# A change to a kernel

A Trainium2 kernel in Tile. Each change is traced through the code before it is run; then its result is given, and at the end why.

## The inputs

From the reference program:

~~~python
kernel_name = 'mk_conv_attn_hybrid_d2_conv_nhwc256_8cb289'
~~~

The reference program's inputs, by name, type and shape:

~~~text
x: float32 [8, 32, 32, 256]
L0_conv_conv_w: float32 [3, 3, 256, 192]
L0_conv_conv_b: float32 [192]
L0_conv_qkv_w: float32 [256, 192]
L0_conv_qkv_b: float32 [192]
L0_conv_attn_w: float32 [64, 64]
L0_conv_attn_b: float32 [64]
L0_conv_key_rel_w: float32 [63, 8]
L0_conv_key_rel_h: float32 [63, 8]
L1_attn_W_q: float32 [256, 128]
L1_attn_W_k: float32 [256, 128]
L1_attn_W_v: float32 [256, 128]
L1_attn_W_o: float32 [128, 256]
L1_attn_b_o: float32 [256]
L1_ffn_Wr: float32 [256, 8]
L1_ffn_br: float32 [8]
L1_ffn_W1: float32 [8, 256, 512]
L1_ffn_b1: float32 [8, 512]
L1_ffn_W2: float32 [8, 512, 256]
L1_ffn_b2: float32 [8, 256]
L1_ffn_gamma: float32 [256]
L1_ffn_beta: float32 [256]
~~~

## The kernel

This version passes the check below. Parts that the changes do not touch are left out, as marked.

~~~python
import math
from collections import deque
from contextlib import ExitStack
import concourse.bass as bass
import concourse.tile as tile
from concourse import mybir
from concourse._compat import with_exitstack
from concourse.masks import make_identity
FP = mybir.dt.float32
FR = mybir.dt.float32r
I32 = mybir.dt.int32
AF = mybir.ActivationFunctionType
ALU = mybir.AluOpType
AX = mybir.AxisListType
PSUM = bass.MemoryType.PSUM
P = 128
B, HH, WW, C = 8, 32, 32, 256
S = HH * WW
NT = S // P
KC = C // P
NH, DH, DK = 8, 8, 64
HG = 4
NG = NH // HG
CO = C - DK
U = 128
E, F = 8, 512
NF = F // P
TOPK = 2
IB = 256
R_M, R_Y = 32, 96
NIB = IB // P
GSIZE = 8
# ... lines 33 to 59 left out
):
# ... lines 61 to 63 left out
    const = ctx.enter_context(tc.tile_pool(name="const", bufs=1))
# ... lines 65 to 69 left out
    ident = const.tile([P, P], FP, tag="ident", name="ident")
# ... lines 71 to 82 left out
        nc.scalar.activation(y, y, AF.Exp, scale=-0.5)
# ... lines 84 to 87 left out
    def layer_stats(pool, st, mv, n, eps):
        for i in range(n):
            nc.vector.bn_aggr(mv[:, i, :], st[:, i : i + 1, :])
        rsqrt(pool, mv[:, 0:n, 1], eps)
    with ExitStack() as ph:
# ... lines 93 to 99 stand in the diff
        def load_image(b):
            t = work.tile([P, NT, C], FP, tag="T", name="T", bufs=2)
            for g in range(2):
                nc.sync.dma_start(
                    out=t[:, 4 * g : 4 * g + 4, :], in_=xt[b, g * 512 : g * 512 + 512].rearrange("(p k) c -> p k c", k=4)
                )
# ... lines 106 to 124 stand in the diff
        rawc = rawc.rearrange("p (a b n) -> p b a n", a=3, b=3)
        convw = wp.tile([P, 6, 3 * KC, CO], FP, tag="convw", name="convw")
        cw = convw.rearrange("p j (a k) o -> p j a (k o)", k=KC)
        nc.scalar.mul(cw[:, 0], rawc[:, 0], 0.25)
# ... lines 129 to 148 left out
        for kc in range(KC):
# ... lines 150 to 156 left out
        kqb = wp.tile([P, 1], FP, tag="kqb", name="kqb")
        nc.vector.tensor_copy(kqb, pkb[:, 0:1])
        kqs = wp.tile([P, 1], FP, tag="kqs", name="kqs")
# ... lines 160 to 168 left out
        wqkv1 = wp.tile([P, 3, KC, U], FP, tag="wqkv1", name="wqkv1")
# ... lines 170 to 177 left out
        gavg = wp.tile([P, P // GSIZE, GSIZE], FP, tag="gavg", name="gavg")
# ... lines 179 to 181 left out
        gavg = gavg.rearrange("p g d -> p (g d)")
# ... lines 183 to 188 left out
        rel = []
        M = 2 * HH - 1
        for n, table in (("h", key_rel_h), ("w", key_rel_w)):
# ... lines 192 to 198 left out
            tab = pt_tile(f"tab{n}")
            base, bd = tab[:, 0:M], tab[:, 512 : 512 + M * HG]
            nc.vector.tensor_copy(base, pt[:, 0:M])
            if n == "w":
# ... lines 203 to 205 left out
                base = steps
# ... lines 207 to 215 left out
        bhs, bws = rel
        KM = wp.tile([P, NH, S], FR, tag="KM", name="KM")
# ... lines 218 to 231 left out
        KMb = KM.bitcast(FP)
# ... lines 233 to 235 left out
        vkh = vk[:, :, 0 : NH * (DH + 1)].rearrange("p j (h d) -> p j h d", d=DH + 1)
        nc.gpsimd.memset(vkh[:, :, :, DH : DH + 1], 1.0)
        kds = [drw.tile([2, DK, S], FP, tag=f"kd{i}", name=f"kd{i}") for i in range(2)]
        fds = [[drw.tile([96 * HG, S], FP, tag=f"fd{i}{g}", name=f"fd{i}{g}") for g in range(NG)] for i in range(2)]
        fys = [[drw.tile([2, P, S], FP, tag=f"fy{i}{g}", name=f"fy{i}{g}") for g in range(NG)] for i in range(2)]
# ... lines 241 to 247 left out
        class Fill:
# ... lines 249 to 256 left out
            def send(self, us):
                self.step()
                self.left += us
                while self.dense and self.left > 0:
                    cost = next(self.dense[0], None)
                    if cost is None:
                        self.dense.popleft()
                    else:
                        self.left -= cost
                        self.owed -= cost
                self.left = min(self.left, 0.0)
            def add(self, work, cost):
                self.dense.append(work)
                self.owed += cost
            def finish(self):
                while self.chains or self.dense:
                    self.send(1e9)
# ... lines 274 to 302 stand in the diff
            nc.vector.tensor_tensor(dm, dm, var, ALU.add)
# ... lines 304 to 339 stand in the diff
            kd = kds[b % 2]
# ... lines 341 to 347 stand in the diff
                        pv[:, j, :],
                        lhsT=base[kc][:, j * P : (j + 1) * P],
                        rhs=qkvw[:, kc, 2 * DK : 3 * DK],
# ... lines 351 to 364 stand in the diff
                [base[kc].rearrange("p (y q k) -> p k y q", q=NQ, k=4)[:, r] for kc in range(KC)] for r in range(4)
            )
            def inner(j, kc, q=slice(0, NQ)):
                return V[j][:, kc, NQ : NQ + HH * NQ].rearrange("p (y q) -> p y q", q=NQ)[:, :, q]
            def dve(out, a, f, b, op=ALU.add):
                nc.vector.scalar_tensor_tensor(out, a, f, b, ALU.mult, op)
            def pool(out, a, b, op):
                nc.gpsimd.tensor_tensor(out, a, b, op)
# ... lines 373 to 402 stand in the diff
                for i in range(4):
                    nc.sync.dma_start(
                        out=qs.bitcast(FP)[32 * i : 32 * i + 32, g],
                        in_=kqb_[DK + 32 * g : DK + 32 * g + 32, i // 2, :],
                    )
            fd = fds[b % 2]
            for g in range(NG):
                for c in range(2):
                    nc.sync.dma_start(
                        out=fd[g].rearrange("(l c p) s -> c p l s", c=2, p=32)[c, :, 0:2],
                        in_=kqb_[DK + 32 * g : DK + 32 * g + 32],
                    )
            for g in range(NG):
                nc.gpsimd.tensor_copy(
# ... lines 417 to 437 stand in the diff
                        rhs=src[:, :, i * 32 : (i + 1) * 32],
# ... lines 439 to 471 stand in the diff
            for i, j in enumerate(pair):
                for dy in range(3):
                    for kc in range(KC):
# ... lines 475 to 487 left out
            else:
# ... lines 489 to 498 left out
                else:
                    for k in range(4):
                        nc.vector.scalar_tensor_tensor(
                            Tg[:, k], sd[k % 2], float(2**k), Tg[:, k], ALU.mult, ALU.add
                        )
            yield 0.36
        class Unit:
# ... lines 506 to 512 stand in the diff
                    nc.sync.dma_start(out=self.Fb[0 : R_M + 64, a], in_=fd[:, :, cols])
                for l in range(2):
                    r = R_Y + 16 * l
                    for a in range(2):
                        nc.sync.dma_start(
# ... lines 518 to 554 stand in the diff
                        out=self.Fb[R_M : R_M + 33 : 32, :, h],
                        in_=mb.bitcast(FP)[h : 2 * HG : HG].unsqueeze(1).to_broadcast([2, 2, 512]),
                    )
            def weigh(self, j, hl):
                if j not in self.pts:
                    self.pts[j] = pt_tile("PT").rearrange("p (h s) -> p h s", h=HG)
                st = st_tile("st")
                nc.tensor.matmul(
                    st,
                    lhsT=KM[:, self.g * HG + hl, j * P : (j + 1) * P],
                    rhs=self.F[:, j // 4, hl, :],
                    start=True,
# ... lines 567 to 573 stand in the diff
                for hl in range(HG):
                    nc.tensor.matmul(
                        self.po[32 * hl : 32 * hl + 32, :],
                        lhsT=vk[:, j, (self.g * HG + hl) * (DH + 1) : (self.g * HG + hl) * (DH + 1) + 32],
                        rhs=pt[:, hl, :],
                        start=j == 0,
                        stop=j == NT - 1,
                    )
                if j == NT - 1:
# ... lines 583 to 589 stand in the diff
                        self.os[:, i : 512 : 4],
                        ident,
                    )
                pav = pa.rearrange("p (i h c) -> p i h c", i=4, h=HG)
                rc = work.tile([P, 4, HG, 1], FP, tag="rc", name="rc")
                nc.vector.reciprocal(rc, pav[:, :, :, DH : DH + 1])
                nc.vector.tensor_tensor(
                    at[:, self.half * 4 : self.half * 4 + 4, self.g * 32 : self.g * 32 + 32].rearrange(
                        "p i (h d) -> p i h d", d=DH
                    ),
                    pav[:, :, :, 0:DH],
                    rc.to_broadcast([P, 4, HG, DH]),
                    ALU.mult,
# ... lines 603 to 661 stand in the diff
                        pv[:, j, :],
                        lhsT=sec.nT[:, kc, t * P : (t + 1) * P],
                        rhs=wqkv1[:, 2, kc, :],
                        start=kc == 0,
                        stop=kc == KC - 1,
                    )
# ... lines 668 to 756 stand in the diff
                    self.turn()
            def turn(self):
                blk, i, pr = self.scored.pop(0)
                for c in range(2):
                    tp = st_tile("tp").rearrange("p (j t) -> p j t", j=4)
# ... lines 762 to 764 left out
                    dst = blk.pt[:, c * 4 : c * 4 + 4, i * P : (i + 1) * P]
# ... lines 766 to 773 left out
            def drain(self, ahead):
                while self.scored:
                    self.turn()
                    ahead(2)
                while self.turned:
                    self.turned.pop(0).finish()
# ... lines 780 to 830 stand in the diff
                            pa[:, i, :], lhsT=os[:, i * P : (i + 1) * P], rhs=wo, start=True, stop=True
                        )
                    for i in range(NIB):
# ... lines 834 to 837 left out
                for i in range(NIB):
                    it = ib * NIB + i
                    att.scores(blk, i, sec.qk[:, 0, it * P : (it + 1) * P], sec.qk[:, 1], blk.rs, 1.0 / math.sqrt(U))
# ... lines 841 to 847 stand in the diff
            layer_stats(work, sums.pop(b), mv2[:, b], NT, 1e-5)
            shift = work.tile([P, 2, NT], FP, tag="shift", name="shift")
            nc.vector.tensor_tensor(shift[:, 0, :], mv2[:, b, :, 0], mv2[:, b, :, 1], ALU.mult)
# ... lines 851 to 863 stand in the diff
            yield None
# ... lines 865 to 871 stand in the diff
                )
            nc.vector.tensor_copy(meanT[:, :, b], pmt[:, 0:KC])
            del T[b]
            yield None
        with tc.manual_schedule():
            nc.scalar.preload_act_table_set(LNEXP)
# ... lines 878 to 898 stand in the diff
    fw = ctx.enter_context(tc.tile_pool(name="fw", bufs=2))
    work = ctx.enter_context(tc.tile_pool(name="fwork", bufs=2))
    ps_t = ctx.enter_context(tc.tile_pool(name="ps_t", bufs=2, space=PSUM))
# ... lines 902 to 922 left out
        return small.tile(shape, FP, tag=name, name=name)
    plog = ps_t.tile([P, 512], FP, tag="t", name="plog")
    for kc in range(KC):
# ... lines 926 to 933 left out
        nc.scalar.activation(dst, d, AF.Exp, accum_out=s)
# ... lines 935 to 1007 left out
    def load_image(b):
        t = work.tile([P, NT, C], FP, tag="T2", name="T2")
        nc.sync.dma_start(out=t, in_=Td[b])
        return t
# ... lines 1012 to 1027 left out
    nxt = load_experts(0)
    tn = load_image(0)
    for b in range(B):
        ws, Tb = nxt, tn
        if b + 1 < B:
            tn = load_image(b + 1)
            nxt = load_experts(b + 1)
# ... lines 1035 to 1040 left out
        for kc in range(KC):
            for q in range(2):
                tp = ps_t.tile([P, 4, P], FP, tag="t", name="tp2")
                for j in range(4):
                    nc.tensor.transpose(tp[:, j, :], n2[:, q * 4 + j, kc * P : (kc + 1) * P], ident)
                dst = n2T[:, kc, q * 512 : (q + 1) * 512]
                src = tp.rearrange("p j t -> p (j t)")
# ... lines 1048 to 1052 left out
        for q in range(2):
# ... lines 1054 to 1069 left out
            st = work.tile([P, 4, 6], FP, tag="fst", name="fst")
            mv = work.tile([P, 4, 2], FP, tag="fmv", name="fmv")
# ... lines 1072 to 1124 left out
def kernel(**inputs):
# ... lines 1126 to 1132 left out
    for name in _INS:
        a = _np.ascontiguousarray(inputs[name])
        arrays[f"in_{name}_dram"] = a
        args.append(nc.dram_tensor(f"in_{name}_dram", a.shape, _mybir.dt.from_np(a.dtype), kind="ExternalInput").ap())
    for i, (shape, dtype) in enumerate(_OUTS):
        dt = _mybir.dt.from_np(_np.dtype(dtype))
        args.append(nc.dram_tensor(f"out_{i}_dram", shape, dt, kind="ExternalOutput").ap())
# ... lines 1140 to 1143 left out
~~~

## The check

Each version is built for the chip and then run in the instruction-level simulator with its race detector on. The run must end, and the outputs must be finite and agree with the reference within bounds. A version can fail by a data race, a semaphore race, a deadlock, NaN or inf, wrong values, a read of memory that it has not written, or a refusal by the build. The simulator fills memory that was never written with NaN and refuses most reads of bytes that still belong to an earlier tile. Tile gives a tile its slot at its first write; tiles of one tag take their slots in the order in which the code first writes them, while other ready work may be reordered; a deadlock over slots is found when the kernel is built.

## Change 1, to the kernel above

~~~diff
--- before.py
+++ after.py
@@ -93,7 +93,7 @@
         wp = ph.enter_context(tc.tile_pool(name="wp", bufs=1))
         work = ph.enter_context(tc.tile_pool(name="work", bufs=1))
         drw = ph.enter_context(tc.tile_pool(name="drw", bufs=1, space=bass.MemoryType.DRAM))
-        ps_lg = ph.enter_context(tc.tile_pool(name="ps_lg", bufs=2, space=PSUM))
+        ps_lg = ph.enter_context(tc.tile_pool(name="ps_lg", bufs=4, space=PSUM))
         ps_st = ph.enter_context(tc.tile_pool(name="ps_st", bufs=2, space=PSUM))
         ps_mi = ph.enter_context(tc.tile_pool(name="ps_mi", bufs=1, space=PSUM))
         ps_po = ph.enter_context(tc.tile_pool(name="ps_po", bufs=1, space=PSUM))
@@ -106,19 +106,21 @@
             return t
         T = {0: load_image(0)}
         def lg_tile(name):
-            return ps_lg.tile([P, 2, 512], FP, tag="lg", name=name)
+            return ps_lg.tile([P, 512], FP, tag="lg", name=name)
         def st_tile(name):
             return ps_st.tile([P, 512], FP, tag="st", name=name)
         def mi_tile(name):
             return ps_mi.tile([P, 512], FP, tag="mi", name=name)
         def pt_tile(name, dt=FP):
             return work.tile([P, 2048], dt, tag="pt", name=name, bufs=3)
-        def f_tile(name, dt=FR):
-            return work.tile([P, 2, HG, 512], dt, tag="F", name=name, bufs=3)
+        def f_tile(name, place, dt=FR):
+            return work.tile([P, 2, HG, 512], dt, tag=f"F{place}", name=name)
+        def b_tile(name, dt=FP):
+            return work.tile([P, S], dt, tag="b", name=name, bufs=3)
         qkvw = wp.tile([P, KC, 3 * DK], FP, tag="qkvw", name="qkvw")
         raww = pt_tile("raww")[:, 0 : KC * 3 * DK].rearrange("p (k o) -> p k o", k=KC)
         nc.scalar.dma_start(out=raww, in_=qkv_w.rearrange("(k p) o -> p k o", p=P))
-        rawc = f_tile("rawc", FP).rearrange("p a h s -> p (a h s)")[:, 0 : 9 * KC * CO]
+        rawc = f_tile("rawc", 2, FP).rearrange("p a h s -> p (a h s)")[:, 0 : 9 * KC * CO]
         nc.scalar.dma_start(
             out=rawc.rearrange("p (m o) -> p m o", o=CO), in_=conv_w.rearrange("a b (k p) o -> p (a b k) o", p=P)
         )
@@ -274,29 +276,24 @@
         fill = Fill()
         ready = {}
         def normalise(b):
-            st = work.tile([P, KC, 2, 6], FP, tag="gst", name="gst")
-            mv = work.tile([P, KC, 2], FP, tag="gmv", name="gmv")
-            def turned(kc):
+            st = work.tile([P, KC, 2, 6], FP, tag="lst", name="gst")
+            mv = work.tile([P, KC, 2], FP, tag="lmv", name="gmv")
+            def turned(kc, g):
                 tp = lg_tile("tpx")
-                for j in range(NT):
-                    nc.tensor.transpose(
-                        tp[:, j // 4, j % 4 : 512 : 4],
-                        T[b][:, j, kc * P : (kc + 1) * P],
-                        ident,
-                    )
+                for k in range(4):
+                    nc.tensor.transpose(tp[:, k:512:4], T[b][:, 4 * g + k, kc * P : (kc + 1) * P], ident)
                 return tp
             for kc in range(KC):
-                tp = turned(kc)
-                for q in range(2):
-                    nc.vector.bn_stats(st[:, kc, q, :], tp[:, q, :])
+                for g in range(2):
+                    nc.vector.bn_stats(st[:, kc, g, :], turned(kc, g))
+                    yield None
                 nc.vector.bn_aggr(mv[:, kc, :], st[:, kc].rearrange("p q s -> p (q s)"))
-                yield None
             mean, var = mv[:, :, 0:1], mv[:, :, 1:2]
             yield None
             pm = lg_tile("pm")
-            nc.tensor.matmul(pm[:, 0, 0:KC], lhsT=gavg, rhs=mv[:, :, 0], start=True, stop=True)
+            nc.tensor.matmul(pm[:, 0:KC], lhsT=gavg, rhs=mv[:, :, 0], start=True, stop=True)
             gm = work.tile([P, KC, 1], FP, tag="gm", name="gm")
-            nc.vector.tensor_copy(gm[:, :, 0], pm[:, 0, 0:KC])
+            nc.vector.tensor_copy(gm[:, :, 0], pm[:, 0:KC])
             dm = work.tile([P, KC, 1], FP, tag="dm", name="dm")
             nc.vector.tensor_tensor(dm, mean, gm, ALU.subtract)
             nc.vector.tensor_tensor(dm, dm, dm, ALU.mult)
@@ -304,36 +301,40 @@
             yield None
             yield None
             pv = lg_tile("pv")
-            nc.tensor.matmul(pv[:, 0, 0:KC], lhsT=gavg, rhs=dm[:, :, 0], start=True, stop=True)
+            nc.tensor.matmul(pv[:, 0:KC], lhsT=gavg, rhs=dm[:, :, 0], start=True, stop=True)
             gr = work.tile([P, KC], FP, tag="gr", name="gr")
-            nc.vector.tensor_copy(gr, pv[:, 0, 0:KC])
+            nc.vector.tensor_copy(gr, pv[:, 0:KC])
             rsqrt(work, gr, 1e-5)
-            base = [
-                work.tile([P, S], FP, tag="v1", name="base"),
-                work.tile([P, S], FP, tag="pr", name="base", bufs=2),
-            ]
-            for kc in range(KC):
-                tp = turned(kc)
-                nc.vector.tensor_scalar(
-                    base[kc], tp.rearrange("p a s -> p (a s)"), gm[:, kc, :], gr[:, kc : kc + 1], ALU.subtract, ALU.mult
-                )
-                yield None
+            for _ in range(3):
+                yield None
+            base = [b_tile("base") for kc in range(KC)]
+            for g in range(2):
+                for kc in range(KC):
+                    nc.vector.tensor_scalar(
+                        base[kc][:, g * 512 : g * 512 + 512],
+                        turned(kc, g),
+                        gm[:, kc, :],
+                        gr[:, kc : kc + 1],
+                        ALU.subtract,
+                        ALU.mult,
+                    )
+                    yield None
             nc.gpsimd.tensor_tensor(T[b], T[b], l0b.to_broadcast([P, NT, C]), ALU.add)
-            kq = work.tile([P, S], FP, tag="pr", name="kq", bufs=2)
+            kq = b_tile("kq")
             kqh = work.tile([P, 2, S], FR, tag="kqh", name="kqh")
             kqb_ = kqh.bitcast(FP)
-            pk = lg_tile("pk")
             for q in range(2):
+                pk = lg_tile("pk")
                 for kc in range(KC):
                     nc.tensor.matmul(
-                        pk[:, q, :],
+                        pk,
                         lhsT=qkvw[:, kc, 0 : 2 * DK],
                         rhs=base[kc][:, 512 * q : 512 * (q + 1)],
                         start=kc == 0,
                         stop=kc == KC - 1,
                     )
                 c = slice(q * 512, (q + 1) * 512)
-                nc.vector.tensor_scalar(kq[:, c], pk[:, q, :], kqb, kqs, ALU.add, ALU.mult)
+                nc.vector.tensor_scalar(kq[:, c], pk, kqb, kqs, ALU.add, ALU.mult)
                 nc.scalar.copy(kqh[:, 0, c], kq[:, c])
                 nc.gpsimd.tensor_tensor(kqh[:, 1, c], kq[:, c], kqh[:, 0, c], ALU.subtract)
                 yield None
@@ -341,7 +342,10 @@
             nc.sync.dma_start(out=kd.rearrange("l p s -> p l s"), in_=kqb_[0:DK])
             ready[b] = kqb_
             yield None
-            pv = lg_tile("pvv")[:, 0].rearrange("p (j c) -> p j c", c=DK)
+            while b > 0 and (done[b - 1] < NT or not may_query.get(b)):
+                yield None
+            qs, qx = queries(b)
+            pv = mi_tile("pvv").rearrange("p (j c) -> p j c", c=DK)
             for j in range(NT):
                 for kc in range(KC):
                     nc.tensor.matmul(
@@ -351,14 +355,19 @@
                         start=kc == 0,
                         stop=kc == KC - 1,
                     )
-                if j == 3:
+                if j % 2:
                     yield None
             v0[b] = work.tile([P, NT, DK], FP, tag="v0", name="v0")
             nc.vector.tensor_tensor(v0[b], pv, vb.unsqueeze(1).to_broadcast([P, NT, DK]), ALU.add)
             yield None
-            while b > 0 and done[b - 1] < NT:
-                yield None
             yield from combine(b, base)
+            yield from features(b, qs, qx)
+            yield None
+            yield None
+            yield None
+            units[b, 0] = Unit(b, 0)
+            yield None
+        may_query, units = {}, {}
         v0 = {}
         def combine(b, base):
             d0, d1, d2, d3 = (
@@ -373,30 +382,30 @@
             for kc in range(KC):
                 dve(inner(5, kc), d1[kc], -4.0, d3[kc])
                 dve(inner(0, kc), d0[kc], -4.0, d2[kc])
-            for kc in range(KC):
                 pool(inner(1, kc), inner(5, kc), inner(0, kc), ALU.add)
                 pool(inner(2, kc), inner(5, kc), inner(0, kc), ALU.subtract)
-            for kc in range(KC):
                 pool(inner(0, kc), d3[kc], d1[kc], ALU.subtract)
                 pool(inner(5, kc), d2[kc], d0[kc], ALU.subtract)
+                yield None
             done[b] = 0
             fill.add(convolve_pair(b, 0, (1, 2)), 12 * 0.36)
             yield None
+            yield None
             h, t = slice(1, NQ), slice(0, NQ - 1)
             for kc in range(KC):
-                yield None
                 dve(inner(3, kc), inner(5, kc), 2.0, inner(0, kc))
                 dve(inner(4, kc), inner(5, kc), -2.0, inner(0, kc))
+                yield None
                 dve(inner(5, kc), inner(5, kc), -4.0, d2[kc], ALU.subtract)
                 dve(inner(0, kc), d1[kc], -4.0, inner(0, kc))
                 dve(inner(0, kc, h), d3[kc][:, :, t], 4.0, inner(0, kc, h))
                 pool(inner(5, kc, t), inner(5, kc, t), d0[kc][:, :, h], ALU.add)
+                yield None
             for g, pair in ((0, (3, 4)), (0, (0, 5)), (1, (1, 2)), (1, (3, 4)), (1, (0, 5))):
                 fill.add(convolve_pair(b, g, pair), 12 * 0.36)
-            yield None
         def queries(b):
             kqb_ = ready.pop(b)
-            scr = f_tile("scr").rearrange("p w h s -> p (w h s)")
+            scr = f_tile("scr", b % 2).rearrange("p w h s -> p (w h s)")
             qs = scr[:, 0 : 2 * S].rearrange("p (g s) -> p g s", g=NG)
             qx = scr[:, 2 * S : 4 * S].rearrange("p (g s) -> p g s", g=NG)
             for g in range(NG):
@@ -417,21 +426,18 @@
                     qx[:, g].rearrange("p (x y) -> p y x", y=HH), qs[:, g].rearrange("p (y x) -> p y x", x=WW)
                 )
             return qs, qx
-        def keys(b):
+        def keys(b, g):
+            hs = slice(g * HG, (g + 1) * HG)
             for i in range(4):
                 nc.sync.dma_start(
-                    out=KMb[8 * i : 8 * i + 8], in_=kds[b % 2][i % 2].rearrange("(d h) s -> d h s", h=NH)
+                    out=KMb[8 * i : 8 * i + 8, hs],
+                    in_=kds[b % 2][i % 2].rearrange("(d h) s -> d h s", h=NH)[:, hs],
                 )
         def features(b, qs, qx):
-            turned = [
-                work.tile([P, 2, S], FR, tag="kqh", name="rel"),
-                pt_tile("rel", FR).rearrange("p (l s) -> p l s", l=2),
-            ]
-            for which, half in ((1, 0), (1, 1), (0, 0), (0, 1)):
-                pr = lg_tile("prel").rearrange("p a (i g s) -> p (a i) g s", g=NG, s=32)
-                tab, src = ((bhs, qs), (bws, qx))[which]
-                for n in range(16):
-                    i = half * 16 + n
+            def piece(tab, src, q):
+                pr = lg_tile("prel").rearrange("p (i g s) -> p i g s", g=NG, s=32)
+                for n in range(8):
+                    i = q * 8 + n
                     nc.tensor.matmul(
                         pr[:, n],
                         lhsT=tab[:, (WW - 1 - i) * HG : (2 * WW - 1 - i) * HG],
@@ -439,33 +445,39 @@
                         start=True,
                         stop=True,
                     )
-                    if n == 7:
-                        yield None
-                if which == 0:
-                    rows = pt_tile("rel", FR).rearrange("p (g l s) -> p g l s", g=NG, l=2)
+                return pr
+            for q in range(4):
+                pr = piece(bhs, qs, q).rearrange("p i g s -> p g i s")
+                r = b_tile("rel", FR).rearrange("p (l g s) -> p l g s", l=2, g=NG)
+                hi, lo = (r[:, l].rearrange("p g (i s) -> p g i s", s=32) for l in range(2))
+                nc.scalar.copy(hi, pr)
+                nc.vector.tensor_tensor(lo, pr, hi, ALU.subtract)
                 for g in range(NG):
-                    if which == 0:
-                        ps = pr[:, :, g, :]
-                        hi, lo = (rows[:, g, l].rearrange("p (y x) -> p y x", x=WW) for l in range(2))
-                    else:
-                        ps = pr[:, :, g, :].rearrange("p x y -> p y x")
-                        hi, lo = (
-                            turned[g][:, l].rearrange("p (y x) -> p y x", x=WW)[:, :, half * 16 : half * 16 + 16]
-                            for l in range(2)
-                        )
+                    nc.sync.dma_start(
+                        out=fys[b % 2][g][:, :, q * 256 : q * 256 + 256].rearrange("l p s -> p l s"),
+                        in_=r.bitcast(FP)[:, :, g],
+                    )
+                yield None
+            whole = work.tile([P, 2, S], FR, tag="kqh", name="rel")
+            turned = [[whole[:, l] for l in range(2)], [b_tile("rel", FR) for l in range(2)]]
+            for q in range(4):
+                pr = piece(bws, qx, q)
+                for g in range(NG):
+                    ps = pr[:, :, g].rearrange("p x y -> p y x")
+                    hi, lo = (t.rearrange("p (y x) -> p y x", x=WW)[:, :, q * 8 : q * 8 + 8] for t in turned[g])
                     nc.scalar.copy(hi, ps)
                     nc.vector.tensor_tensor(lo, ps, hi, ALU.subtract)
-                    if which == 0:
-                        nc.sync.dma_start(
-                            out=fys[b % 2][g][:, :, half * 512 : half * 512 + 512].rearrange("l p s -> p l s"),
-                            in_=rows.bitcast(FP)[:, g],
-                        )
-                    elif half == 1:
-                        tb = turned[g].bitcast(FP)
-                        dst = fds[b % 2][g][R_M * HG : (R_M + 64) * HG].rearrange("(l p) s -> p l s", p=P)
-                        for p in (slice(HG, 64), slice(64, P)):
-                            nc.sync.dma_start(out=dst[p], in_=tb[p])
-                yield None
+                if q < 3:
+                    yield None
+            for g in range(NG):
+                dst = fds[b % 2][g][R_M * HG : (R_M + 64) * HG].rearrange("(l p) s -> p l s", p=P)
+                for p in (slice(HG, 64), slice(64, P)):
+                    if g == 0:
+                        nc.sync.dma_start(out=dst[p], in_=whole.bitcast(FP)[p])
+                    else:
+                        for l in range(2):
+                            nc.sync.dma_start(out=dst[p, l], in_=turned[g][l].bitcast(FP)[p])
+            yield None
         done = {}
         def convolve_pair(b, g, pair):
             pc = mi_tile("pc")[:, 0 : 2 * CO].rearrange("p (j o) -> p j o", j=2)
@@ -506,7 +518,7 @@
             def __init__(self, b, n):
                 self.half, self.g = divmod(n, NG)
                 g, cols = self.g, slice(self.half * 512, self.half * 512 + 512)
-                self.F = f_tile("F")
+                self.F = f_tile("F", 2 if n == 3 else (b + n) % 2)
                 self.Fb = self.F.bitcast(FP)
                 fd = fds[b % 2][g].rearrange("(r h) s -> r h s", h=HG)
                 for a in range(2):
@@ -518,37 +530,40 @@
                             out=self.Fb[r : r + 16, a],
                             in_=fys[b % 2][g][l, 64 * a : 64 * a + 64, cols].rearrange("(i h) s -> i h s", h=HG),
                         )
-                self.mx = work.tile([P, 4, HG], FP, tag="mx", name="mx", bufs=2)
-                self.scored = 0
+                self.mx = work.tile([P, 2, 4, HG], FP, tag="mx", name="mx", bufs=2)
+                self.scored = self.gathered = 0
                 self.pts = {}
                 self.po = None
             def score(self):
-                i, hl = divmod(self.scored, HG)
+                n, a = divmod(self.scored, 2)
+                i, hl = divmod(n, HG)
                 self.scored += 1
                 lg = lg_tile("lg")
-                for a in range(2):
-                    nc.tensor.matmul(
-                        lg[:, a, :],
-                        lhsT=self.F[:, a, hl, i * P : (i + 1) * P],
-                        rhs=KM[:, self.g * HG + hl, a * 512 : (a + 1) * 512],
-                        start=True,
-                        stop=True,
-                    )
-                nc.vector.tensor_reduce(
-                    self.mx[:, i, hl : hl + 1], lg.rearrange("p a s -> p (a s)"), AX.X, ALU.max, negate=True
+                nc.tensor.matmul(
+                    lg,
+                    lhsT=self.F[:, a, hl, i * P : (i + 1) * P],
+                    rhs=KM[:, self.g * HG + hl, a * 512 : (a + 1) * 512],
+                    start=True,
+                    stop=True,
                 )
+                nc.vector.tensor_reduce(self.mx[:, a, i, hl : hl + 1], lg, AX.X, ALU.max, negate=True)
             def fold(self):
+                assert self.scored == 32
+                m = self.mx[:, 0]
+                nc.vector.tensor_tensor(m, m, self.mx[:, 1], ALU.min)
                 mh = work.tile([P, 4, 2, HG], FR, tag="mh", name="mh", bufs=2)
-                nc.vector.tensor_copy(mh[:, :, 0, :], self.mx)
-                nc.vector.tensor_tensor(mh[:, :, 1, :], self.mx, mh[:, :, 0, :], ALU.subtract)
-                pm = lg_tile("pmx")[:, 0, :]
+                nc.vector.tensor_copy(mh[:, :, 0, :], m)
+                nc.vector.tensor_tensor(mh[:, :, 1, :], m, mh[:, :, 0, :], ALU.subtract)
+                self.mh = mh
+            def fold_in(self):
+                pm = lg_tile("pmx")
                 for i in range(4):
                     nc.tensor.transpose(
                         pm[0:8, i * P : (i + 1) * P],
-                        mh.bitcast(FP)[:, i].rearrange("p l h -> p (l h)"),
+                        self.mh.bitcast(FP)[:, i].rearrange("p l h -> p (l h)"),
                         ident,
                     )
-                mb = work.tile([8, 512], FR, tag="aT", name="mb")
+                mb = work.tile([8, 512], FR, tag="os", name="mb")
                 nc.vector.tensor_copy(mb, pm[0:8])
                 for h in range(HG):
                     nc.sync.dma_start(
@@ -567,7 +582,8 @@
                     stop=True,
                 )
                 nc.scalar.activation(self.pts[j][:, hl, :], st, AF.Exp)
-            def gather(self, j):
+            def gather(self):
+                j, self.gathered = self.gathered, self.gathered + 1
                 if self.po is None:
                     self.po = ps_po.tile([P, 512], FP, tag="po", name="po")
                 pt = self.pts.pop(j)
@@ -583,7 +599,7 @@
                     self.os = work.tile([P, 512], FP, tag="os", name="os")
                     nc.scalar.copy(self.os, self.po)
             def settle(self, at):
-                pa = lg_tile("pa")[:, 0, :]
+                pa = lg_tile("pa")
                 for i in range(4):
                     nc.tensor.transpose(
                         pa[:, i * P : (i + 1) * P],
@@ -603,59 +619,64 @@
                 )
         class Second:
             def __init__(self, b):
-                big = f_tile("nqk", FP).rearrange("p w h s -> p (w h s)")
+                big = f_tile("nqk", 2, FP).rearrange("p w h s -> p (w h s)")
                 self.nT = big[:, 0 : 2 * S].rearrange("p (k s) -> p k s", k=KC)
                 self.qk = big[:, 2 * S : 4 * S].rearrange("p (i s) -> p i s", i=2)
-                self.v = work.tile([P, NT, U], FP, tag="v1", name="v1")
-        def project(b, at, sec, half, gaps):
+                self.v = b_tile("v1").rearrange("p (t u) -> p t u", u=U)
+        def project(b, sec, half, gaps):
             ts = range(half * 4, half * 4 + 4)
             cols = slice(half * 512, (half + 1) * 512)
+            at = ats[b]
             tp = lg_tile("tpa")
             for j, t in enumerate(ts):
-                nc.tensor.transpose(tp[0:DK, 0, j * P : (j + 1) * P], at[:, t, :], ident)
+                nc.tensor.transpose(tp[0:DK, j * P : (j + 1) * P], at[:, t, :], ident)
             aT = work.tile([DK, 512], FP, tag="aT", name="aT")
-            nc.vector.tensor_copy(aT, tp[0:DK, 0, :])
+            nc.vector.tensor_copy(aT, tp[0:DK])
             for _ in range(gaps[0]):
                 yield None
-            assert done[b] >= half * 4 + 4
-            pp = lg_tile("pp")[:, 0, 0 : 4 * DK].rearrange("p (t c) -> p t c", c=DK)
+            assert done[b] == NT
+            pp = lg_tile("pp")[:, 0 : 4 * DK].rearrange("p (t c) -> p t c", c=DK)
             for j in range(4):
                 nc.tensor.matmul(pp[:, j, :], lhsT=aT[:, j * P : (j + 1) * P], rhs=aw, start=True, stop=True)
             Th = T[b][:, half * 4 : half * 4 + 4]
             nc.vector.tensor_tensor(Th[:, :, CO:C], pp, Th[:, :, CO:C], ALU.add)
             st = work.tile([P, 4, 6], FP, tag="lst", name="lst")
             mv = work.tile([P, 4, 2], FP, tag="lmv", name="lmv")
+            yield None
             for j in range(4):
                 nc.vector.bn_stats(st[:, j, :], Th[:, j, :])
+                if j % 2:
+                    yield None
             layer_stats(work, st, mv, 4, 1e-5)
             for _ in range(gaps[1]):
                 yield None
-            tps = lg_tile("tpn")
+            tps = [lg_tile("tpn") for kc in range(KC)]
             for j in range(4):
                 n = work.tile([P, 2 * CO], FP, tag="n", name="n", bufs=2)[:, 0:C]
                 nc.vector.tensor_scalar(n, Th[:, j, :], mv[:, j, 0:1], mv[:, j, 1:2], ALU.subtract, ALU.mult)
                 for kc in range(KC):
-                    nc.tensor.transpose(tps[:, kc, j * P : (j + 1) * P], n[:, kc * P : (kc + 1) * P], ident)
+                    nc.tensor.transpose(tps[kc][:, j * P : (j + 1) * P], n[:, kc * P : (kc + 1) * P], ident)
                 nc.gpsimd.tensor_tensor(Th[:, j, :], Th[:, j, :], n, ALU.add)
             for kc in range(KC):
                 if kc == 0:
-                    nc.vector.tensor_copy(sec.nT[:, kc, cols], tps[:, kc, :])
+                    nc.vector.tensor_copy(sec.nT[:, kc, cols], tps[kc])
                 else:
-                    nc.scalar.copy(sec.nT[:, kc, cols], tps[:, kc, :])
+                    nc.scalar.copy(sec.nT[:, kc, cols], tps[kc])
             nc.gpsimd.tensor_tensor(Th, Th, bo.to_broadcast([P, 4, C]), ALU.add)
             for _ in range(gaps[2]):
                 yield None
-            pq = lg_tile("pq")
             for i in range(2):
+                pq = lg_tile("pq")
                 for kc in range(KC):
                     nc.tensor.matmul(
-                        pq[:, i, :], lhsT=wqkv1[:, i, kc, :], rhs=sec.nT[:, kc, cols], start=kc == 0, stop=kc == KC - 1
+                        pq, lhsT=wqkv1[:, i, kc, :], rhs=sec.nT[:, kc, cols], start=kc == 0, stop=kc == KC - 1
                     )
                 if i == 0:
-                    nc.vector.tensor_copy(sec.qk[:, i, cols], pq[:, i, :])
+                    nc.vector.tensor_copy(sec.qk[:, i, cols], pq)
                 else:
-                    nc.scalar.copy(sec.qk[:, i, cols], pq[:, i, :])
-            pv = lg_tile("pv1")[:, 0, :].rearrange("p (j u) -> p j u", u=U)
+                    nc.scalar.copy(sec.qk[:, i, cols], pq)
+                yield None
+            pv = lg_tile("pv1").rearrange("p (j u) -> p j u", u=U)
             for j, t in enumerate(ts):
                 for kc in range(KC):
                     nc.tensor.matmul(
@@ -668,89 +689,104 @@
             nc.scalar.copy(sec.v[:, half * 4 : half * 4 + 4, :], pv)
             yield None
         NU = 2 * NG
-        LAG = 2
-        def first_layer(b, units):
-            at = work.tile([P, NT, DK], FP, tag="at", name="at")
-            if b > 0:
-                fill.chains.append(token_mean(b - 1))
-            sec = None
+        def take_values(b):
+            nc.gpsimd.tensor_copy(vkh[:, :, :, 0:DH], v0.pop(b).rearrange("p j (h d) -> p j h d", d=DH))
+        def fetch(b):
+            T[b] = load_image(b)
+            for _ in range(4):
+                yield None
+        def pace(b, s, p):
+            if done.get(b, NT) < NT:
+                left, later = 4 * (15 - s) - p, 5.0 if s < NT else 0.0
+            else:
+                left, later = 4 * (32 - s + 15) - p, 5.0
+            return max(fill.owed - later, 0.0) / max(left, 1)
+        ats = {}
+        def settle(b, n):
+            if n == 0:
+                ats[b] = work.tile([P, NT, DK], FP, tag="at", name="at")
+            units[b, n].settle(ats[b])
+        def first_layer(b):
             more = b + 1 < B
-            lead = NT + LAG
-            for s in range(units[0].scored // 2, NU * NT + lead + 1):
-                u, j = divmod(s, NT)
-                w, k = divmod(s - lead, NT)
-                g, l = divmod(s - lead - 1, NT)
-                score, weigh = u < NU, 0 <= w < NU
-                if s % NT == 0 and 0 < u <= NU:
-                    units[u - 1].fold()
-                    if u < NU - 1:
-                        units.append(Unit(b, u + 1))
-                if s == 12 and more:
-                    T[b + 1] = load_image(b + 1)
-                    fill.chains.append(normalise(b + 1))
-                if s == 3 * NT + 4:
-                    sec = Second(b)
-                    fill.chains.append(project(b, at, sec, 0, (2, 4, 2)))
-                if s == 4 * NT + 3 and more:
-                    while b + 1 not in ready:
-                        fill.send(0.4)
-                    qs = queries(b + 1)
-                us = 0.13
-                if done[b] < NT:
-                    us = fill.owed / (2 * max(17 - s, 1))
-                if score:
-                    units[u].score()
-                if weigh:
-                    units[w].weigh(k, 0)
-                if not score:
-                    fill.send(0.2)
-                if score:
-                    units[u].score()
-                if weigh:
-                    units[w].weigh(k, 1)
-                if score:
-                    fill.send(us)
-                if 0 <= g < NU:
-                    units[g].gather(l)
-                if weigh:
-                    units[w].weigh(k, 2)
-                if g > 0 and l == 0:
-                    units[g - 1].settle(at)
-                fill.send(us if score else 0.2)
-                if weigh:
-                    units[w].weigh(k, 3)
-            while fill.chains:
-                fill.send(0.4)
-            assert done[b] == NT
-            rel = None
-            if more:
-                keys(b + 1)
-                rel = features(b + 1, *qs)
-            fill.send(0.7)
-            if more:
-                next(rel)
-            units[NU - 1].settle(at)
-            fill.send(0.7)
-            for c in project(b, at, sec, 1, (1, 6, 1)):
-                if c is None:
-                    fill.send(0.6)
-            if more:
-                next(rel)
-            return sec, rel
+            for s in range(NU * NT):
+                n, j = divmod(s, NT)
+                unit = units[b, n]
+                nxt = (b, n + 1) if n + 1 < NU else (b + 1, 0) if more else None
+                if s == 0:
+                    if b > 0:
+                        keys(b, 1)
+                elif s == NT:
+                    units[b, 2] = Unit(b, 2)
+                    if b > 0:
+                        while fill.chains:
+                            fill.send(0.4)
+                        second_layer(b - 1, sec, units[b, 0].gather, units[b, 2])
+                        fill.chains.append(token_mean(b - 1))
+                    else:
+                        units[b, 0].gather()
+                    if more:
+                        fill.chains.append(fetch(b + 1))
+                        fill.chains.append(normalise(b + 1))
+                elif s == NT + 1:
+                    units[b, 3] = Unit(b, 3)
+                elif s == 2 * NT:
+                    may_query[b + 1] = True
+                elif s == 3 * NT and more:
+                    keys(b + 1, 0)
+                    units[b + 1, 1] = Unit(b + 1, 1)
+                for p in range(HG):
+                    place = 4 * j + p
+                    unit.weigh(j, p)
+                    if nxt in units:
+                        u = units[nxt]
+                        while u.scored < min(32, (place - 3) * 4 // 3 + 1):
+                            u.score()
+                        if place == 28:
+                            u.fold()
+                        elif place == 30:
+                            u.fold_in()
+                    elif nxt is not None:
+                        assert place < 28
+                    if p == 1:
+                        if j > 0:
+                            unit.gather()
+                        elif n > 1:
+                            units[b, n - 1].gather()
+                        elif s == 0 and b > 0:
+                            units[b - 1, NU - 1].gather()
+                    if place == 3:
+                        if n > 0:
+                            settle(b, n - 1)
+                        elif b > 0:
+                            settle(b - 1, NU - 1)
+                    if s == 0 and p == 2:
+                        take_values(b)
+                    if s == 1 and p == 0 and b > 0:
+                        sec = Second(b - 1)
+                        for half in range(2):
+                            fill.chains.append(project(b - 1, sec, half, (2, 4, 2)))
+                    fill.send(pace(b, s, p) * (0.6 if p == 1 else 1.13))
         class Attention:
             def __init__(self):
                 self.scored, self.turned = [], []
                 self.beside = lambda: None
             def scores(self, blk, i, q, k, rs, scale):
-                lg = lg_tile("lg1")
+                lg = [lg_tile("lg1") for h in range(2)]
+                nm = work.tile([P, 3], FP, tag="nm", name="nm", bufs=4)
                 for h in range(2):
-                    nc.tensor.matmul(lg[:, h, :], lhsT=q, rhs=k[:, h * 512 : (h + 1) * 512], start=True, stop=True)
-                lg = lg.rearrange("p h k -> p (h k)")
-                nm = work.tile([P, 1], FP, tag="nm", name="nm", bufs=4)
-                nc.vector.tensor_reduce(nm, lg, AX.X, ALU.max, negate=True)
-                nc.vector.tensor_scalar(nm, nm, scale, None, ALU.mult)
-                pr = work.tile([P, S], FP, tag="pr", name="pr", bufs=2)
-                nc.scalar.activation(pr, lg, AF.Exp, bias=nm, scale=scale, accum_out=rs[:, i : i + 1])
+                    nc.tensor.matmul(lg[h], lhsT=q, rhs=k[:, h * 512 : (h + 1) * 512], start=True, stop=True)
+                    nc.vector.tensor_reduce(nm[:, h : h + 1], lg[h], AX.X, ALU.max, negate=True)
+                nc.vector.tensor_scalar(nm[:, 2:3], nm[:, 0:1], nm[:, 1:2], scale, ALU.min, ALU.mult)
+                pr = b_tile("pr")
+                for h in range(2):
+                    nc.scalar.activation(
+                        pr[:, h * 512 : (h + 1) * 512],
+                        lg[h],
+                        AF.Exp,
+                        bias=nm[:, 2:3],
+                        scale=scale,
+                        accum_out=rs[:, h, i : i + 1],
+                    )
                 self.scored.append((blk, i, pr))
                 self.beside()
                 if len(self.scored) > 1:
@@ -780,51 +816,36 @@
         class Block:
             def __init__(self, finish):
                 self.pt = pt_tile("pt").rearrange("p (j q) -> p j q", j=NT)
-                self.rs = work.tile([P, NIB], FP, tag="rs", name="rs", bufs=4)
+                self.rs = work.tile([P, 2, NIB], FP, tag="rs", name="rs", bufs=4)
                 self._finish = finish
             def finish(self):
                 rc = work.tile([P, NIB], FP, tag="rc1", name="rc1", bufs=2)
-                nc.vector.reciprocal(rc, self.rs)
+                nc.vector.tensor_tensor(rc, self.rs[:, 0], self.rs[:, 1], ALU.add)
+                nc.vector.reciprocal(rc, rc)
                 self._finish(self.pt, rc)
         att = Attention()
-        def take_values(b):
-            nc.gpsimd.tensor_copy(
-                vkh[:, :, :, 0:DH], v0.pop(b).rearrange("p j (h d) -> p j h d", d=DH)
-            )
-        def second_layer(b, sec, rel):
-            more = b + 1 < B
+        def second_layer(b, sec, before, unit):
             st2 = work.tile([P, NT, 6], FP, tag="lst2", name="lst2")
-            units = []
-            if more:
-                take_values(b + 1)
-            pieces = [2]
+            hooks = [before]
             def beside():
-                if more and pieces[0] < 8:
-                    next(rel)
-                    pieces[0] += 1
-                    if pieces[0] in (6, 8):
-                        units.append(Unit(b + 1, pieces[0] // 2 - 3))
-                    fill.send(0.35)
-                else:
-                    ahead(2)
+                if hooks:
+                    hooks.pop()()
+                fill.send(0.35)
             def ahead(n):
-                for _ in range(n if units else 0):
-                    units[0].score()
+                for _ in range(n if unit else 0):
+                    unit.score()
                 fill.send(0.35)
             att.beside = beside
             for ib in range(S // IB):
                 def finish(pt, rc, ib=ib):
-                    po = ps_po.tile([P, 512], FP, tag="po", name="po1")
+                    po = lg_tile("po1")
                     for jc in range(NT):
                         nc.tensor.matmul(
                             po[:, 0:IB], lhsT=sec.v[:, jc, :], rhs=pt[:, jc, :], start=jc == 0, stop=jc == NT - 1
                         )
                     os = work.tile([P, 512], FP, tag="os", name="os1")[:, 0:IB]
                     nc.scalar.copy(os, po[:, 0:IB])
-                    if ib >= 2:
-                        ahead(2)
-                    else:
-                        fill.send(0.5)
+                    ahead(2 if ib >= 2 else 0)
                     pa = st_tile("pa1").rearrange("p (i c) -> p i c", c=C)
                     for i in range(NIB):
                         nc.tensor.matmul(
@@ -841,7 +862,6 @@
             ahead(2)
             att.drain(ahead)
             sums[b] = st2
-            return units
         sums = {}
         def token_mean(b):
             nc.sync.dma_start(out=Td[b], in_=T[b])
@@ -851,13 +871,11 @@
             nc.vector.tensor_reduce(shift[:, 1, 0:1], shift[:, 0, :], AX.X, ALU.add)
             for _ in range(3):
                 yield None
-            pm = lg_tile("pmean")[:, 0, :]
+            pm = lg_tile("pmean")
             for t in range(NT):
                 nc.tensor.matmul(
                     pm[0:1, 0:C], lhsT=mv2[:, b, t, 1:2], rhs=T[b][:, t, :], start=t == 0, stop=t == NT - 1
                 )
-                if t == 3:
-                    yield None
             nc.tensor.matmul(pm[0:1, C : C + 1], lhsT=shift[:, 1, 0:1], rhs=inv_s, start=True, stop=True)
             off = work.tile([1, 1], FP, tag="off", name="off")
             nc.scalar.copy(off, pm[0:1, C : C + 1])
@@ -865,7 +883,7 @@
             mrow = work.tile([1, 2 * CO], FP, tag="n", name="mrow", bufs=2)[:, 0:C]
             nc.vector.tensor_scalar(mrow, pm[0:1, 0:C], 1.0 / S, off, ALU.mult, ALU.subtract)
             yield None
-            pmt = lg_tile("pmt")[:, 0, :]
+            pmt = lg_tile("pmt")
             for kc in range(KC):
                 nc.tensor.matmul(
                     pmt[:, kc : kc + 1], lhsT=mrow[:, kc * P : (kc + 1) * P], rhs=one, start=True, stop=True
@@ -878,21 +896,26 @@
             fill.chains.append(normalise(0))
             while fill.chains:
                 fill.send(1.0)
-            rel = features(0, *queries(0))
-            keys(0)
-            while 0 not in v0:
+            units[0, 1] = Unit(0, 1)
+            for g in range(NG):
+                keys(0, g)
+            for _ in range(32):
+                units[0, 0].score()
+                fill.send(0.2)
+            units[0, 0].fold()
+            fill.send(0.4)
+            units[0, 0].fold_in()
+            fill.send(2.0)
+            for b in range(B):
+                first_layer(b)
+            units[B - 1, NU - 1].gather()
+            settle(B - 1, NU - 1)
+            sec = Second(B - 1)
+            for half in range(2):
+                fill.chains.append(project(B - 1, sec, half, (1, 3, 1)))
+            while fill.chains:
                 fill.send(1.0)
-            take_values(0)
-            units = []
-            for i in range(8):
-                fill.send(1.5)
-                next(rel)
-            for g in range(NG):
-                units.append(Unit(0, g))
-            fill.send(5.0)
-            for b in range(B):
-                sec, rel = first_layer(b, units)
-                units = second_layer(b, sec, rel)
+            second_layer(B - 1, sec, lambda: None, None)
             fill.chains.append(token_mean(B - 1))
             fill.finish()
     small = ctx.enter_context(tc.tile_pool(name="small", bufs=1))
~~~

### Trace

1. Hunks in order.
- PSUM: `ps_lg` goes from 2 two-bank buffers to 4 one-bank buffers.
- SBUF tags: `F` (bufs=3) becomes `F0`, `F1` and `F2`. A new tag `b` has 3 buffers of 4 KiB and replaces `v1` and `pr`. `gst`/`gmv` move to `lst`/`lmv`.
- `normalise` now also runs the wait, `queries`, `combine`, `features` and `Unit(b, 0)`, and `pvv` moves to `mi_tile`.
- `keys` is split by head group, and `features` works in quarters.
- `Unit` scores 32 half rows. `fold` splits into `fold` and `fold_in`, and `mb` moves from tag `aT` to tag `os`.
- `project` gets new yields and one-bank tiles.
- `first_layer` is rewritten, and `second_layer(b-1)` now runs inside layer b at `s == NT`.
- `scores` uses two lg tiles and two accumulator columns, and `po1` moves to `lg_tile`.
- `token_mean` and the driver are adapted.

2. PSUM and SBUF space. The banks are lg 4, st 2, mi 1 and po 1, which makes 8 of 8. The old split was 4 + 2 + 1 + 1. The `F` tiles stay at 3 x 16 KiB, and `v1` + 2 `pr` = 12 KiB equals 3 `b` tiles. Growth is tens of bytes (`mx`, `rs`, `nm`). `rawc` needs 9*2*192 = 3456 of 4096 elements. Space closes.

3. Do the F places collide? In layer b, units 0 and 2 use place b%2, unit 1 uses (b+1)%2, and unit 3 uses 2. `Unit(b, 2)` is made at s=8, after unit 0 was weighed at s=0..7. `queries(b+1)` takes (b+1)%2 only after `may_query[b + 1] = True` at s=16, when unit 1 is fully weighed. `Unit(b+1, 1)` takes b%2 at s=24, after unit 2. `Second(b-1)` takes place 2 at s=1 and is last read at s=8, and `Unit(b, 3)` follows at s=9. All closed.

4. Is `Unit(b + 1, 1)` at s=24 made after `features(b+1)` stored its rows? After the wait there are 5 yields for pvv, 8 in `combine` and 8 in `features`. Units of sends run 4 per s, so 21 steps from s=16 reach about s=22. `Fill.step` is left out, so one step per send is assumed and the margin is not proven. The assertion `place < 28` guards unit 0 only.

5. KM halves. `keys(b + 1, 0)` at s=24 overwrites heads 0..3. Unit 3 has g=1 and reads heads 4..7, and unit 2 ended at s=23. `keys(b, 1)` comes at s=0, before unit 1 of that layer is scored. Closed by `hs = slice(g * HG, (g + 1) * HG)`.

6. `pvv` in the single mi bank stays open over four yields. Could a `pc` tile from `convolve_pair` come in between? The wait `done[b - 1] < NT` stands before it, and image b's work is added only in `combine`, afterwards. The increment of `done` is not printed, but the order shown leaves the dense queue empty. For b=0 it is empty too.

7. Tag `b`. `base` x2 and `kq` fill three slots. `kq` is read last before `ready[b]`, and `base` last in `combine`, both before the `rel` tiles. In the second layer `v1` plus at most two live `pr` tiles (a turn follows when `len(self.scored) > 1`) make three. It fits.

8. Scores. At place 28, `min(32, 25*4//3 + 1)` = 32, so `assert self.scored == 32` holds. The two maxima are stored negated, and `ALU.min` of them is right. In `scores`, `nm[:, 2:3]` is the min times the scale, also right. The two `rs` rows are added in `finish`.

9. Tag `os` has no `bufs` argument in a pool with bufs=1, so it has one slot. Its users are:
- `self.os` in `gather`
- `mb` in `fold_in`
- `os1` in the second layer's `finish`

Trace layer b=1. At s=1..7, p=1, `unit.gather()` handles j=0..6 of unit (1,0). `fold_in` at s=7 writes `mb` and its DMAs read it, so that tile can be released.

10. At s=8 the code calls `second_layer(b - 1, sec, units[b, 0].gather, units[b, 2])` before the `p` loop. The first `scores` calls `beside()`, and `hooks.pop()()` runs the gather of j=7. Then `self.os = work.tile([P, 512], FP, tag="os", name="os")` is written by `nc.scalar.copy(self.os, self.po)`. The `os` slot now belongs to unit (1,0).

11. Who reads that tile last? `settle`, through the transposes of `self.os[:, i : 512 : 4]`. It is called by `if place == 3: if n > 0: settle(b, n - 1)`, which at s=8 is p=3. That is after `second_layer` has been emitted entirely. No other line settles unit (1,0).

12. Inside `second_layer`, the first `finish` allocates `os = work.tile([P, 512], FP, tag="os", name="os1")` and writes it with `nc.scalar.copy(os, po[:, 0:IB])`. That write needs the slot, and the slot is released only after the transposes of step 11. The tensor engine must first run the `pa` matmuls with `lhsT=os[:, i * P : (i + 1) * P]`, which wait for this write. Under `tc.manual_schedule()` the transposes stand behind them.

13. Could reordering rescue it? `settle` writes into `pa = lg_tile("pa")`, and lg tiles are first written in code order. Later `lg1` and `po1` tiles of the remaining blocks stand ahead of it. The `po1` of the first block cannot be released, because its copy to `os1` is the blocked write. Each later `po1` must be copied to its own `os1`, which is behind it too. With four lg slots the queue fills before `pa`. The cycle is closed on either reading.

14. Does b=0 avoid it? Yes: its s=8 branch only calls `units[b, 0].gather()`, and settle comes three quarters later. The last image's second layer runs after `settle(B - 1, NU - 1)` and is also safe. Layers 1 to 7 all meet the cycle. The older order settled each unit before its second layer started.

15. Weighing. The slot cycle on `os` is certain from the printed lines and is found while the kernel is built, before any value can be wrong. The pacing question of step 4 is only possible. The forecast is a deadlock: `os1` waits for unit (1,0)'s `os`, whose last reader is queued after `os1`'s own reader.

Verdict before the run: it deadlocks (chance of passing: 4 in 100).

### Result

The version deadlocked.

~~~text
DeadlockException: Deadlock detected!
Tile os1_2706 (needed by I-2707, InstTensorCopy from kernel.py::847) is waiting for a slot of tag 'os' of pool 'work' (bufs=1); all of that tag's slots are held by os_2611.
If the tiles on a line above must be live at the same time, raise bufs= for their tag or give some of them another tag.
  line 1163, in kernel: with _tile.TileContext(nc) as tc:
~~~

## Trying a fix

Steps 10 to 12 found it. `os_2611` is unit (1,0)'s tile, held by `bufs=1` until `settle`; `os1_2706`, first written by I-2707, the copy at line 847, stands ahead of that reader. A repair must settle before the first `finish`, needing no extra space.

~~~diff
--- before.py
+++ after.py
@@ -721,8 +721,9 @@
                         while fill.chains:
                             fill.send(0.4)
-                        second_layer(b - 1, sec, units[b, 0].gather, units[b, 2])
+                        second_layer(b - 1, sec, [lambda: settle(b, 0), units[b, 0].gather], units[b, 2])
                         fill.chains.append(token_mean(b - 1))
                     else:
                         units[b, 0].gather()
+                        settle(b, 0)
                     if more:
                         fill.chains.append(fetch(b + 1))
@@ -756,7 +757,7 @@
                             units[b - 1, NU - 1].gather()
                     if place == 3:
-                        if n > 0:
+                        if n > 1:
                             settle(b, n - 1)
-                        elif b > 0:
+                        elif n == 0 and b > 0:
                             settle(b - 1, NU - 1)
                     if s == 0 and p == 2:
@@ -827,5 +828,5 @@
         def second_layer(b, sec, before, unit):
             st2 = work.tile([P, NT, 6], FP, tag="lst2", name="lst2")
-            hooks = [before]
+            hooks = list(before)
             def beside():
                 if hooks:
@@ -916,5 +917,5 @@
             while fill.chains:
                 fill.send(1.0)
-            second_layer(B - 1, sec, lambda: None, None)
+            second_layer(B - 1, sec, [], None)
             fill.chains.append(token_mean(B - 1))
             fill.finish()
~~~

The first `beside` gathers and the second settles unit (b,0); both precede the first `finish`, which needs both score rows of its block. The old `at` tile was last read by `project`, drained before. `pa` needs one lg slot, free once the exponentials have run. Image 0 settles at once, and each unit settles exactly once. No space is added. The pacing of step 4 and faults in layers that the build had not reached remain the main risk. Chance of passing: 77 in 100.

The patched version passed the check.

The run confirms that the four hunks together pass the check; the patched version was not run on a chip. No run tested a hunk alone. The patch cures the fault, because the last readers of unit (b,0)'s `os` tile are now emitted before any `os1` write of the second layer that its gather is hooked into.

"A repair must settle before the first `finish`" is too strong: a separate tag for `os1` would also part the two tiles, but its space is unproven. The patch gives up the settling at `place == 3` for units (b,0), and no other part of the change. For image 0, where no second layer stands in between, that move adds order that this fault did not ask for.

## Why change 1 failed

With one slot for a tag, the next tile's first write waits for the last read of the tile before it. That read must therefore not need, directly, in its engine's queue or through the slots of another tag, any instruction that depends on the new write. Here the transposes that read the old tile stand on the tensor engine behind the `pa` matmuls, which depend on the new write. The slot count comes from `tc.tile_pool(name="work", bufs=1)`, since no `os` tile passes its own `bufs`. Before the change, `units[NU - 1].settle(at)` stood in `first_layer`, ahead of the call of `second_layer`.

On a chip. The build stops while the instructions are being ordered, so no program exists and nothing reaches a chip.

The trace in hindsight. Steps 9 to 12 decided it: one `os` slot, the gather hooked inside the second layer, and the settle after it.

Step 1, "`normalise` now also runs the wait, `queries`, `combine`, `features` and `Unit(b, 0)`", is false for two of them: the old `normalise` already ran the wait on `done[b - 1]` and `combine`. The change puts the wait before `pvv` and adds `may_query` to it.

Step 2, "Growth is tens of bytes (`mx`, `rs`, `nm`)", is false for the three named: 128 + 32 + 32 = 192 bytes per partition by element counts. After the dropped `gst` and `gmv` (112) the net is 80.

Step 4, "21 steps from s=16 reach about s=22", is loose: at four sends per `s`, 21 / 4 = 5.25 gives s=21. The three further yields before `Unit(b, 0)` bring s=22.

Step 4 also rests on the left-out `step`, and step 13's account of reordering is partly inferred. The first result leaves the pacing open, but the patched version keeps those lines and passes.

To carry over. When a call that emits a long run of work is moved between a tile's write and its last read, list every tag that the moved work also writes, and count its slots. Where the slots do not suffice for both tiles, check that the last read does not stand behind work that needs the new write. Emitting that read before the first such write is enough where the read does not need, through the slots of another tag, any instruction that depends on the new write; a further slot or a separate tag, where space allows, would also serve.
